# A change to a kernel

A Trainium2 kernel in raw Bass. Each change is traced through the code before it is run; then its result is given, and at the end why.

## The kernel

This version passes the check below.

~~~python
from contextlib import ExitStack
import concourse.bass as bass
from concourse import mybir
ALU = mybir.AluOpType
ACT = mybir.ActivationFunctionType
F32 = mybir.dt.float32
BF16 = mybir.dt.bfloat16
I16 = mybir.dt.int16
AX_X = mybir.AxisListType.X
P = 128
QMAX = 127.0
SMALLEST_SCALE = 1e-8
MAGIC = 12582912.0
LOW = 0x4200
PAD = 4
STEP = 14
def adaln_ffn(nc, x, x_windows, cond_ctx_bias, taps_cut, w_gate_up, w_down, out):
    N, C, L = x.shape
    BLOCK = 4 * PAD
    CI = P // BLOCK
    GROUPS = C // CI
    INTER = w_gate_up.shape[0]
    assert N == P and CI == 8 and L == 512
    KT = L // P
    JT = -(-INTER // P)
    TAIL = INTER - (JT - 1) * P
    REACH = BLOCK + 2 * PAD
    SPAN = 512 // CI
    SPANS = L // SPAN
    PER_SPAN = SPAN // BLOCK
    LEAST = 2 * PAD
    LEFT = LEAST - 2 * PAD
    WIDTH = LEFT + REACH
    SLOTS = GROUPS * SPANS
    SHARED = STEP - LEAST
    WINDOWS = (SPAN - LEAST) // STEP + 1
    CUT_WIDTH = LEAST + 2 * SHARED
    SLAB = SPANS * WINDOWS * N
    assert x_windows.shape == (GROUPS, P, SPANS, WINDOWS * N) and STEP * (WINDOWS - 1) + BLOCK == SPAN + 2 * PAD
    assert taps_cut.shape == (P, GROUPS * CI * CUT_WIDTH)
    TPG = CI * P
    TILES = C
    PIECES = ((0, 512), (512, 512), (1024, INTER - 1024))
    NP = len(PIECES)
    HALF = L // 2
    H_BUFS, SG_BUFS, HQ_BUFS, HQT_BUFS, XO_BUFS, YQ_BUFS, WDQ_BUFS = 3, 2, 2, 6, 4, 4, 2
    LAG = 4
    LATE = 8
    W_SLOTS = 10
    LAST_BY_DVE = PIECES[2][0]
    FRONT = 8
    with ExitStack() as ctx:
        def sb(name, shape, dt=F32):
            return ctx.enter_context(nc.sbuf_tensor(name, shape, dt))
        def sem(name):
            return ctx.enter_context(nc.semaphore(name))
        xq_mem = sb("xq_mem", [P, C * KT * N], BF16)
        wgu_t = sb("wgu_t", [P, 2, KT, INTER], BF16)
        wd_t = sb("wd_t", [P, JT, L], BF16)
        wd_scale_row = sb("wd_scale_row", [P, L])
        gu_scale_row = sb("gu_scale_row", [P, 2, INTER])
        sg_mem = sb("sg_mem", [P, SG_BUFS * INTER])
        slab0 = sb("slab0", [P, SLAB])
        slab1 = sb("slab1", [P, SLAB])
        y_mem = sb("y_mem", [P, CI * L])
        h_mem = sb("h_mem", [P, H_BUFS * INTER])
        hq_mem = sb("hq_mem", [P, (HQ_BUFS + HQT_BUFS) * (JT * P // 2) + 2 * L])
        yq_mem = sb("yq_mem", [P, YQ_BUFS * L], BF16)
        xo_mem = sb("xo_mem", [P, XO_BUFS * L])
        toeplitz_cut = sb("toeplitz_cut", [P, GROUPS, CI, CUT_WIDTH])
        ident = sb("ident", [P, P])
        ident_bf = sb("ident_bf", [P, P], BF16)
        small_sb = sb("small_sb", [P, N + 2 * C])
        silu_trial = sb("silu_trial", [P, 1])
        shift = sb("shift", [P, C])
        gu_max = sb("gu_max", [P, JT, 2])
        gu_scale = sb("gu_scale", [P, JT, 2])
        gu_inv = sb("gu_inv", [P, JT, 2])
        d_max = sb("d_max", [P, KT])
        d_scale = sb("d_scale", [P, KT])
        d_inv = sb("d_inv", [P, KT])
        y_part = sb("y_part", [P, 2, CI, SPANS // 2])
        y_max = sb("y_max", [P, 2, CI])
        x_scale = sb("x_scale", [P, C])
        x_inv = sb("x_inv", [P, C])
        h_max = sb("h_max", [P, C])
        h_scale = sb("h_scale", [P, C])
        h_inv = sb("h_inv", [P, C])
        slabs = [slab0[:, :].rearrange("p (b n) -> p b n", n=N), slab1[:, :].rearrange("p (b n) -> p b n", n=N)]
        def span_windows(g, i):
            return slabs[g % 2][:, WINDOWS * i:WINDOWS * (i + 1), :]
        xq_t = xq_mem[:, :].rearrange("p (g k t) -> p g k t", g=GROUPS, k=KT)
        y_early = xq_mem[:, 2 * CI * KT * N:].bitcast(F32)
        y = [(y_early if g == 1 else y_mem[:, :]).rearrange("p (c l) -> p c l", c=CI) for g in range(GROUPS)]
        yq = yq_mem[:, :].rearrange("p (c l) -> p c l", c=YQ_BUFS)
        W_WORDS = 2 * L
        W_LOW = 6
        assert W_LOW * W_WORDS <= hq_mem.shape[1] and (W_SLOTS - W_LOW) * W_WORDS <= h_mem.shape[1]
        w_in = [(hq_mem[:, W_WORDS * s:W_WORDS * (s + 1)] if s < W_LOW else
                 h_mem[:, W_WORDS * (s - W_LOW):W_WORDS * (s - W_LOW + 1)]).rearrange("p (m l) -> p m l", m=2)
                for s in range(W_SLOTS)]
        def low_half(words):
            return words.bitcast(BF16).rearrange("p (l h) -> p h l", h=2)[:, 0, :]
        W_LAST = hq_mem.shape[1] - INTER
        assert W_LAST >= W_WORDS * 5
        wd_in = [slab0[:, INTER * i:INTER * (i + 1)] for i in range(KT - 1)] + [hq_mem[:, W_LAST:]]
        HQ_WORDS = JT * P // 2
        assert 3 * INTER <= SLAB and WDQ_BUFS * HQ_WORDS <= XO_BUFS * L
        wdq = [xo_mem[:, b * HQ_WORDS:(b + 1) * HQ_WORDS].bitcast(BF16) for b in range(WDQ_BUFS)]
        h = [h_mem[:, b * INTER:(b + 1) * INTER] for b in range(H_BUFS)]
        sg = [sg_mem[:, b * INTER:(b + 1) * INTER] for b in range(SG_BUFS)]
        hq = [hq_mem[:, b * HQ_WORDS:(b + 1) * HQ_WORDS].bitcast(BF16) for b in range(HQ_BUFS)]
        hq_t = [hq_mem[:, b * HQ_WORDS:(b + 1) * HQ_WORDS].bitcast(BF16).rearrange("p (j n) -> p j n", n=P)
                for b in range(HQ_BUFS, HQ_BUFS + HQT_BUFS)]
        down_out = hq_mem[:, (HQ_BUFS + HQT_BUFS) * HQ_WORDS:].rearrange("p (b l) -> p b l", b=2)
        xo = xo_mem[:, :].rearrange("p (c l) -> p c l", c=XO_BUFS)
        assert LATE * L <= SLAB and LATE % XO_BUFS == 0
        xo_late = slab0[:, 0:LATE * L].rearrange("p (c l) -> p c l", c=LATE)
        def xo_of(i):
            return xo[:, i % XO_BUFS, :] if i < TILES - LATE else xo_late[:, i - (TILES - LATE), :]
        banks = [ctx.enter_context(nc.psum_tensor(f"bank{i}", [P, 512], F32)) for i in range(8)]
        gate_bank, up_bank, down_bank = banks[0:2], banks[2:4], banks[4:6]
        xq_bank, w_bank = gate_bank, up_bank
        def conv_bank(q):
            return banks[(6, 7, 4, 5)[q % 4] if q < FRONT else (6, 7)[q % 2]]
        def conv_before(q):
            return q - 4 if q < FRONT + 2 else q - 2
        BY_ACT = [2, 3, 4, 5] + list(range(SPANS, 2 * SPANS + 2)) + [SLOTS - 1]
        BY_DVE = [q for q in range(SLOTS) if q not in BY_ACT]
        BY_DVE_LATE = min(q for q in BY_DVE if q >= 2 * SPANS)
        def halves(bank):
            return bank[:, :].bitcast(BF16)
        small_in = sem("small_in")
        taps_in = sem("taps_in")
        span_in = [sem(f"span_in{q}") for q in range(SLOTS)]
        taps_cut_in = sem("taps_cut_in")
        w_tile_in = [sem(f"w_tile_in{s}") for s in range(W_SLOTS)]
        wd_tile_in = [sem(f"wd_tile_in{o}") for o in range(KT)]
        ident_step = sem("ident_step")
        ctx_done = sem("ctx_done")
        shift_ready = sem("shift_ready")
        conv_done = sem("conv_done")
        y_ready = sem("y_ready")
        conv_copied = sem("conv_copied")
        y_shifted = sem("y_shifted")
        taps_rest_in = sem("taps_rest_in")
        y_part_ready = sem("y_part_ready")
        y_max_ready = sem("y_max_ready")
        x_scale_ready = sem("x_scale_ready")
        x_inv_ready = sem("x_inv_ready")
        y_rounded = sem("y_rounded")
        yq_ready = sem("yq_ready")
        yq_turned = [sem(f"yq_turned{b}") for b in range(YQ_BUFS)]
        xq_turned = sem("xq_turned")
        xq_copied = sem("xq_copied")
        gu_max_ready = sem("gu_max_ready")
        gu_scale_ready = sem("gu_scale_ready")
        gu_inv_ready = sem("gu_inv_ready")
        w_rounded = sem("w_rounded")
        w_turned = sem("w_turned")
        w_copied = sem("w_copied")
        d_max_ready = sem("d_max_ready")
        d_scale_ready = sem("d_scale_ready")
        d_inv_ready = sem("d_inv_ready")
        d_rounded = sem("d_rounded")
        wdq_ready = sem("wdq_ready")
        wd_turned = [sem(f"wd_turned{b}") for b in range(WDQ_BUFS)]
        wd_row_turned = sem("wd_row_turned")
        wd_row_copied = sem("wd_row_copied")
        pad_zero = sem("pad_zero")
        gate_done = sem("gate_done")
        up_done = sem("up_done")
        gate_scaled = sem("gate_scaled")
        silu_done = sem("silu_done")
        silu_scaled = sem("silu_scaled")
        h_ready = sem("h_ready")
        h_max_ready = sem("h_max_ready")
        h_scale_ready = sem("h_scale_ready")
        h_inv_ready = sem("h_inv_ready")
        last_h_rounded = sem("last_h_rounded")
        last_hq_ready = sem("last_hq_ready")
        last_but_one_ready = sem("last_but_one_ready")
        last_ready = sem("last_ready")
        h_rounded = sem("h_rounded")
        hq_ready = sem("hq_ready")
        hq_turned = [sem(f"hq_turned{b}") for b in range(HQT_BUFS)]
        down_done = sem("down_done")
        down_scaled = sem("down_scaled")
        out_ready = sem("out_ready")
        residual_in = [sem(f"residual_in{t}") for t in range(XO_BUFS)]
        late_residuals_in = sem("late_residuals_in")
        late_stored = sem("late_stored")
        last_down_done = sem("last_down_done")
        last_down_scaled = sem("last_down_scaled")
        stored = [sem(f"stored{t}") for t in range(XO_BUFS)]
        ROW_PARTS = ((0, 4), (4, 8), (8, JT))
        XQ_USES = [("scales", 0, 0), ("scales", 0, 1), ("tokens", 0, 0), ("scales", 1, 0), ("scales", 1, 1),
                   ("scales", 2, 0), ("scales", 2, 1)]
        XQ_BANKS = [gate_bank[0], gate_bank[1], gate_bank[0], gate_bank[1], up_bank[1], down_bank[1], down_bank[0]]
        W_LATE = 6
        SCALED_BY_POOL = (2, 4, 6, JT - 1)
        BY_PE = 2
        def use(kind, part, m):
            return XQ_USES.index((kind, part, m))
        def xq_bank_of(n):
            return XQ_BANKS[n]
        def w_bank_of(j):
            return w_bank[j % 2] if j < W_LATE else down_bank[j % 2]
        SPANS_AT = {0: [10], 1: [11], 2: [12, 13], 3: [14, 15]}
        SPANS_AT.update({5 + i: [16 + i] for i in range(SPANS)})
        SPANS_AT.update({17 + i: [24 + 2 * i, 25 + 2 * i] for i in range(SPANS // 2)})
        CHANNELS_AT = {0: [2, 3], 1: [4], 2: [5], 3: [6], 4: [7]}
        CHANNELS_AT.update({first + i: [c + 2 * i, c + 2 * i + 1]
                            for first, c in ((6, CI), (13, 2 * CI), (21, 3 * CI)) for i in range(CI // 2)})
        EARLY_CHANNELS_AT = {6: CHANNELS_AT.pop(6)}
        LOADS_AT = {4: [16, 17], 5: [18], 6: [19], 7: [20], 8: [21], 9: [22], 10: [23],
                    11: [24], 12: [25], 13: [26], 14: [27], 16: [28], 17: [29], 18: [30], 19: [31]}
        DOWN_AT = {-1: [0], 0: [1], 1: [2], 2: [3]}
        DOWN_ROW_AT = 3
        def down_at(i):
            return DOWN_AT.get(i, [])
        SHIFTS_AT = {1: [9], 2: [10, 11], 3: [12, 13], 4: [14, 15], 5: [16], 6: [17], 20: [31]}
        EARLY_FOLDS_AT = {6: [15]}
        FOLDS_AT = {3: [9], 4: [11], 5: [13]}
        FOLDS_AT.update({i: [q for q in at if q % 2] for i, at in SPANS_AT.items() if at[0] >= 2 * SPANS + 2 and at[-1] % 2})
        FOLDS_AT[7] = [2 * SPANS + 1]
        FOLDS_AT.pop(20)
        GROUP_3_AT = 21
        FOLDS_AT[GROUP_3_AT] = [SLOTS - 1]
        def down_bank_of(i):
            return conv_bank(i) if TILES - 3 <= i < TILES - 1 else down_bank[i % 2]
        def conv_bank_free(engine, q):
            if q in BY_ACT:
                engine.wait_ge(conv_copied, BY_ACT.index(q) + 1)
            else:
                engine.wait_ge(y_ready, BY_DVE.index(q) + 1)
        def rows(j):
            return P if j < JT - 1 else TAIL
        block = ctx.enter_context(nc.Block())
        @block.sync
        def _(sp):
            def load_span(q):
                g, i = divmod(q, SPANS)
                if i == 0 and g == 2:
                    sp.wait_ge(wdq_ready, KT - 1)
                elif i == 0 and g == 3:
                    sp.wait_ge(conv_done, 2 * SPANS)
                sp.dma_start(span_windows(g, i).rearrange("p w n -> p (w n)"), x_windows[g, :, i, :])\
                    .then_inc(span_in[q], 16)
            def load_w(j):
                if j >= W_SLOTS:
                    sp.wait_ge(w_turned, j - W_SLOTS + 1)
                r = rows(j)
                sp.dma_start(w_in[j % W_SLOTS][0:r, :, :], w_gate_up[P * j:P * j + r, :, :])\
                    .then_inc(w_tile_in[j % W_SLOTS], 16)
            def load_w_down(o):
                if o == KT - 1:
                    sp.wait_ge(w_turned, 6)
                else:
                    sp.wait_ge(conv_done, SPANS)
                sp.dma_start(wd_in[o], w_down[P * o:P * (o + 1), :]).then_inc(wd_tile_in[o], 16)
            def turn_w_down(o):
                sp.wait_ge(wdq_ready, o + 1)
                sp.dma_start_transpose(wd_t[:, :, P * o:P * (o + 1)], wdq[o % WDQ_BUFS])\
                    .then_inc(wd_turned[o % WDQ_BUFS], 16)
            def turn_yq(n):
                g, c = divmod(n, CI)
                sp.wait_ge(yq_ready, n - BY_PE + 1)
                sp.dma_start_transpose(xq_t[:, g, :, P * c:P * (c + 1)], yq[:, n % YQ_BUFS, :])\
                    .then_inc(yq_turned[n % YQ_BUFS], 16)
            def load_residual(i):
                sp.dma_start(xo[:, i % XO_BUFS, :], x[:, i, :]).then_inc(residual_in[i % XO_BUFS], 16)
            def turn_hq(i):
                sp.wait_ge(hq_ready, i + 1)
                if i == TILES - 1:
                    sp.wait_ge(last_hq_ready, 1)
                if i >= HQT_BUFS:
                    sp.wait_ge(down_done, i - HQT_BUFS + 1)
                sp.dma_start_transpose(hq_t[i % HQT_BUFS], hq[i % HQ_BUFS]).then_inc(hq_turned[i % HQT_BUFS], 16)
            def load_late_residuals():
                sp.wait_ge(conv_done, 3 * SPANS)
                sp.dma_start(xo_late, x[:, TILES - LATE:TILES, :]).then_inc(late_residuals_in, 16)
            def store(i):
                if i < TILES - 2:
                    sp.wait_ge(out_ready, i + 1)
                else:
                    sp.wait_ge(last_but_one_ready, 1)
                sp.dma_start(out[:, i, :], xo_of(i))\
                    .then_inc(stored[i % XO_BUFS] if i < TILES - LATE else late_stored, 16)
            def store_last(half):
                cols = slice(HALF * half, HALF * (half + 1))
                sp.wait_ge(last_ready, half + 1)
                sp.dma_start(out[:, TILES - 1, cols], xo_of(TILES - 1)[:, cols]).then_inc(late_stored, 16)
            def next_residual(i):
                if XO_BUFS <= i < TILES - LATE:
                    sp.wait_ge(stored[i % XO_BUFS], 16 * (i // XO_BUFS))
                    load_residual(i)
            load_w(0)
            load_w(1)
            load_span(0)
            load_w(2)
            load_span(1)
            load_span(2)
            load_w(3)
            load_span(3)
            load_w(4)
            load_span(4)
            load_span(5)
            load_w(5)
            load_span(6)
            load_span(7)
            load_w(6)
            load_w(7)
            sp.dma_start(toeplitz_cut[:, 1, :, :].rearrange("p c o -> p (c o)"),
                         taps_cut[:, CI * CUT_WIDTH:2 * CI * CUT_WIDTH])\
                .then_inc(taps_rest_in, 16)
            load_span(SPANS)
            load_span(SPANS + 1)
            load_w(8)
            load_w(9)
            load_w(10)
            for q in range(SPANS + 2, SPANS + 4):
                load_span(q)
            for o in range(KT - 1):
                load_w_down(o)
            for q in range(SPANS + 4, 2 * SPANS):
                load_span(q)
            load_w_down(KT - 1)
            for i in range(TILES + 1):
                for o in down_at(i - 2):
                    if o < KT - 1:
                        turn_w_down(o)
                if i == 4:
                    sp.dma_start(toeplitz_cut[:, 2:, :, :].rearrange("p g c o -> p (g c o)"), taps_cut[:, 2 * CI * CUT_WIDTH:])\
                        .then_inc(taps_cut_in, 16)
                for q in LOADS_AT.get(i, []):
                    load_span(q)
                if i == LAG:
                    for b in range(WDQ_BUFS):
                        sp.wait_ge(wd_turned[b], 16 * KT // WDQ_BUFS)
                    for t in range(XO_BUFS):
                        load_residual(t)
                if i == 15:
                    load_late_residuals()
                for n in CHANNELS_AT.get(i - 1, []):
                    turn_yq(n)
                if LAG + 1 <= i < TILES:
                    store(i - LAG - 1)
                    next_residual(i - LAG - 2 + XO_BUFS)
                if i == 1:
                    sp.wait_ge(pad_zero, WDQ_BUFS + HQ_BUFS)
                if KT - 1 in down_at(i - 1):
                    turn_w_down(KT - 1)
                for n in EARLY_CHANNELS_AT.get(i, []):
                    turn_yq(n)
                if i:
                    turn_hq(i - 1)
            for i in range(TILES - LAG - 1, TILES - 1):
                store(i)
            for half in range(2):
                store_last(half)
            for b in range(XO_BUFS):
                sp.wait_ge(stored[b], 16 * ((TILES - LATE) // XO_BUFS))
            sp.wait_ge(late_stored, 16 * (LATE + 1))
        @block.gpsimd
        def _(pool):
            pool.memset(ident[:, :], 0.0).then_inc(ident_step, 1)
            pool.memset(ident_bf[:, :], 0.0).then_inc(ident_step, 1)
            pool.wait_ge(ident_step, 2)
            for m in (ident, ident_bf):
                pool.affine_select(out=m[:, :], in_=m[:, :], compare_op=ALU.not_equal, fill=1.0, base=0,
                                   pattern=[[-1, P]], channel_multiplier=1).then_inc(ident_step, 1)
            def scale_w(j, n):
                assert j in SCALED_BY_POOL
                r = rows(j)
                pool.wait_ge(gu_max_ready, j + n)
                pool.tensor_scalar(gu_scale[0:r, j:j + n, :], gu_max[0:r, j:j + n, :], 1.0 / QMAX, SMALLEST_SCALE,
                                   ALU.mult, ALU.max).then_inc(gu_scale_ready, n)
            def round_w(j):
                r = rows(j)
                pool.wait_ge(gu_inv_ready, j + 1)
                for m in range(2):
                    wj = w_in[j % W_SLOTS][0:r, m, :]
                    last = pool.tensor_scalar(wj, wj, gu_inv[0:r, j, m:m + 1], MAGIC + LOW, ALU.mult, ALU.add)
                last.then_inc(w_rounded, 1)
            def convert_down(o):
                pool.wait_ge(d_rounded, o + 1)
                if o >= WDQ_BUFS:
                    pool.wait_ge(wd_turned[o % WDQ_BUFS], 16 * (o // WDQ_BUFS))
                pool.tensor_scalar(wdq[o % WDQ_BUFS][:, 0:INTER], wd_in[o], -MAGIC, 1.0, ALU.add, ALU.mult)\
                    .then_inc(wdq_ready, 1)
            def convert_y(n):
                g, c = divmod(n, CI)
                pool.wait_ge(y_rounded, n + 1)
                if n >= BY_PE + YQ_BUFS:
                    pool.wait_ge(yq_turned[n % YQ_BUFS], 16 * ((n - BY_PE) // YQ_BUFS))
                pool.tensor_scalar(yq[:, n % YQ_BUFS, :], y[g][:, c, :], -MAGIC, 1.0, ALU.add, ALU.mult)\
                    .then_inc(yq_ready, 1)
            for b in range(WDQ_BUFS):
                pool.memset(wdq[b][:, INTER:JT * P], 0.0).then_inc(pad_zero, 1)
            def shift_span(q):
                g, i = divmod(q, SPANS)
                span = y[g][:, :, SPAN * i:SPAN * (i + 1)]
                pool.wait_ge(shift_ready, 1)
                pool.wait_ge(conv_copied, BY_ACT.index(q) + 1)
                pool.tensor_tensor(span, span, shift[:, CI * g:CI * (g + 1)].unsqueeze(2).broadcast_to([P, CI, SPAN]),
                                   ALU.add).then_inc(y_shifted, 1)
            round_w(0)
            round_w(1)
            scale_w(2, 2)
            shift_span(2)
            shift_span(3)
            round_w(2)
            shift_span(4)
            shift_span(5)
            scale_w(4, 2)
            for j in range(3, 6):
                round_w(j)
            scale_w(6, 1)
            for j in range(6, JT - 1):
                round_w(j)
            scale_w(JT - 1, 1)
            round_w(JT - 1)
            def scale_silu(i, p):
                at, n = PIECES[p]
                s = sg[i % SG_BUFS][:, at:at + n]
                if i == 0:
                    pool.wait_ge(xq_copied, use("scales", p, 1) + 1)
                pool.wait_ge(silu_done, NP * i + p + 1)
                pool.tensor_tensor(s, s, gu_scale_row[:, 1, at:at + n], ALU.mult).then_inc(silu_scaled, 1)
            def add_residual(i):
                if i < TILES - LATE:
                    pool.wait_ge(residual_in[i % XO_BUFS], 16 * (i // XO_BUFS + 1))
                else:
                    pool.wait_ge(late_residuals_in, 16)
                pool.wait_ge(down_scaled, i + 1)
                pool.tensor_tensor(xo_of(i), xo_of(i), down_out[:, i % 2, :], ALU.add).then_inc(out_ready, 1)
            for i in range(TILES):
                if i != 1:
                    scale_silu(i, 0)
                if i >= LAG + 1:
                    add_residual(i - LAG - 1)
                scale_silu(i, 1)
                if i == 0:
                    pool.wait_ge(w_turned, JT)
                    for b in range(HQ_BUFS):
                        pool.memset(hq[b][:, INTER:JT * P], 0.0).then_inc(pad_zero, 1)
                    shift_span(8)
                for o in down_at(i - 1):
                    convert_down(o)
                for n in EARLY_CHANNELS_AT.get(i, []):
                    convert_y(n)
                scale_silu(i, 2)
                if i == 0:
                    scale_silu(1, 0)
                for n in CHANNELS_AT.get(i, []):
                    convert_y(n)
                for q in SHIFTS_AT.get(i, []):
                    shift_span(q)
            for i in range(TILES - LAG - 1, TILES - 2):
                add_residual(i)
        @block.scalar
        def _(act):
            act.dma_start(small_sb[:, :], cond_ctx_bias).then_inc(small_in, 16)
            act.dma_start(toeplitz_cut[:, 0, :, :].rearrange("p c o -> p (c o)"), taps_cut[:, 0:CI * CUT_WIDTH]).then_inc(taps_in, 16)
            act.wait_ge(small_in, 16)
            act.activation(silu_trial[:, :], small_sb[:, 0:1], ACT.Silu)
            def copy_span(q):
                g, i = divmod(q, SPANS)
                if i == 0 and g == 2:
                    act.wait_ge(yq_ready, CI - BY_PE)
                    act.wait_ge(xq_turned, use("tokens", 0, 0) + 1)
                act.wait_ge(conv_done, q + 1)
                act.activation(y[g][:, :, SPAN * i:SPAN * (i + 1)],
                               conv_bank(q)[:, :].rearrange("p (c l) -> p c l", c=CI), ACT.Copy).then_inc(conv_copied, 1)
            def round_y(n):
                g, c = divmod(n, CI)
                yc = y[g][:, c, :]
                act.wait_ge(x_inv_ready, g + 1)
                act.activation(yc, yc, ACT.Copy, bias=MAGIC + (LOW if n < BY_PE else 0), scale=x_inv[:, n:n + 1])\
                    .then_inc(y_rounded, 1)
            def round_down(o):
                act.wait_ge(d_inv_ready, o + 1)
                act.activation(wd_in[o], wd_in[o], ACT.Copy, bias=MAGIC, scale=d_inv[:, o:o + 1])\
                    .then_inc(d_rounded, 1)
            def copy_gate_up(j):
                r = rows(j)
                act.wait_ge(w_turned, j + 1)
                src = w_bank_of(j)[:, :].bitcast(I16).rearrange("p (m k r) -> p m k r", m=2, k=KT)
                act.activation(wgu_t[:, :, :, P * j:P * j + r].rearrange("p m k r -> p (m k) r"),
                               src[:, :, :, 0:r].rearrange("p m k r -> p (m k) r"), ACT.Copy, bias=-float(LOW))\
                    .then_inc(w_copied, 1)
            def copy_xq(n):
                kind, part, m = XQ_USES[n]
                act.wait_ge(xq_turned, n + 1)
                bank = xq_bank_of(n)
                if kind == "scales":
                    first, last = P * ROW_PARTS[part][0], min(P * ROW_PARTS[part][1], INTER)
                    act.activation(gu_scale_row[:, m, first:last], bank[:, 0:last - first], ACT.Copy).then_inc(xq_copied, 1)
                else:
                    act.activation(xq_t[:, 0, :, 2 * P * m:2 * P * (m + 1)],
                                   bank[:, :].bitcast(I16).rearrange("p (k t) -> p k t", k=KT), ACT.Copy,
                                   bias=-float(LOW)).then_inc(xq_copied, 1)
            def copy_down_row():
                act.wait_ge(wd_row_turned, 1)
                act.activation(wd_scale_row[:, :], down_bank[1][:, :], ACT.Copy).then_inc(wd_row_copied, 1)
            copy_span(2)
            copy_span(3)
            copy_gate_up(0)
            copy_gate_up(1)
            copy_span(4)
            copy_span(5)
            copy_xq(0)
            copy_xq(1)
            copy_gate_up(2)
            copy_gate_up(3)
            round_y(0)
            round_y(1)
            copy_gate_up(4)
            copy_xq(2)
            copy_gate_up(5)
            copy_gate_up(6)
            copy_gate_up(7)
            copy_xq(3)
            def silu(i, p):
                at, n = PIECES[p]
                s = sg[i % SG_BUFS][:, at:at + n]
                act.wait_ge(gate_scaled, NP * i + p + 1)
                act.activation(s, s, ACT.Silu, scale=x_scale[:, i:i + 1]).then_inc(silu_done, 1)
            def round_h(i):
                hi = h[i % H_BUFS][:, LAST_BY_DVE if i == TILES - 1 else 0:]
                act.wait_ge(h_inv_ready, i + 1)
                act.activation(hi, hi, ACT.Copy, bias=MAGIC, scale=h_inv[:, i:i + 1]).then_inc(h_rounded, 1)
            def convert_h(i):
                act.wait_ge(h_rounded, i + 1)
                if i >= HQ_BUFS:
                    act.wait_ge(hq_turned[(i - HQ_BUFS) % HQT_BUFS], 16 * ((i - HQ_BUFS) // HQT_BUFS + 1))
                first = LAST_BY_DVE if i == TILES - 1 else 0
                act.activation(hq[i % HQ_BUFS][:, first:INTER], h[i % H_BUFS][:, first:], ACT.Copy, bias=-MAGIC)\
                    .then_inc(hq_ready, 1)
            silu(0, 0)
            copy_xq(4)
            copy_span(8)
            copy_gate_up(8)
            silu(0, 1)
            copy_gate_up(9)
            copy_span(9)
            copy_gate_up(10)
            copy_xq(5)
            for o in down_at(-1):
                round_down(o)
            copy_xq(6)
            for i in range(TILES):
                if i > 1:
                    silu(i, 0)
                if i:
                    silu(i, 1)
                if i == DOWN_ROW_AT + 1:
                    copy_down_row()
                for o in down_at(i - 1) if i else []:
                    round_down(o)
                if i == TILES - 1:
                    silu(i, 2)
                if i:
                    round_h(i - 1)
                for n in EARLY_CHANNELS_AT.get(i, []):
                    round_y(n)
                if i < TILES - 1:
                    silu(i, 2)
                if i == 0:
                    silu(1, 0)
                if i == GROUP_3_AT:
                    convert_h(i - 1)
                for n in CHANNELS_AT.get(i, []):
                    round_y(n)
                for q in SPANS_AT.get(i, []):
                    if q in BY_ACT:
                        copy_span(q)
                if i and i != GROUP_3_AT:
                    convert_h(i - 1)
            round_h(TILES - 1)
            convert_h(TILES - 1)
        @block.vector
        def _(dve):
            def scale_of(top, scale, top_ready, scale_ready, n):
                dve.wait_ge(top_ready, n)
                dve.tensor_scalar(scale, top, 1.0 / QMAX, SMALLEST_SCALE, ALU.mult, ALU.max).then_inc(scale_ready, 1)
            def inverse_of(scale, inv, scale_ready, inv_ready, n):
                dve.wait_ge(scale_ready, n)
                dve.reciprocal(inv, scale).then_inc(inv_ready, 1)
            def weights_top(j):
                r = rows(j)
                dve.wait_ge(w_tile_in[j % W_SLOTS], 16 * (j // W_SLOTS + 1))
                dve.tensor_reduce(gu_max[0:r, j, :], w_in[j % W_SLOTS][0:r, :, :], AX_X, ALU.max,
                                  apply_absolute_value=True).then_inc(gu_max_ready, 1)
            def weights_scale(j, n):
                assert j not in SCALED_BY_POOL
                r = rows(j)
                dve.wait_ge(gu_max_ready, j + n)
                dve.tensor_scalar(gu_scale[0:r, j:j + n, :], gu_max[0:r, j:j + n, :], 1.0 / QMAX, SMALLEST_SCALE,
                                  ALU.mult, ALU.max).then_inc(gu_scale_ready, n)
            def weights_inverse(j, n):
                r = rows(j)
                dve.wait_ge(gu_scale_ready, j + n)
                dve.reciprocal(gu_inv[0:r, j:j + n, :], gu_scale[0:r, j:j + n, :]).then_inc(gu_inv_ready, n)
            def weights_down(o):
                dve.wait_ge(wd_tile_in[o], 16)
                dve.tensor_reduce(d_max[:, o:o + 1], wd_in[o], AX_X, ALU.max,
                                  apply_absolute_value=True).then_inc(d_max_ready, 1)
                scale_of(d_max[:, o:o + 1], d_scale[:, o:o + 1], d_max_ready, d_scale_ready, o + 1)
                inverse_of(d_scale[:, o:o + 1], d_inv[:, o:o + 1], d_scale_ready, d_inv_ready, o + 1)
            def add_shift(q):
                g, i = divmod(q, SPANS)
                if q == BY_DVE_LATE or (i == 0 and g == 3):
                    dve.wait_ge(yq_ready, CI * (1 if g == 2 else 3) - BY_PE)
                    dve.wait_ge(xq_turned, use("tokens", 0, 0) + 1)
                dve.wait_ge(conv_done, q + 1)
                dve.tensor_tensor(y[g][:, :, SPAN * i:SPAN * (i + 1)],
                                  conv_bank(q)[:, :].rearrange("p (c l) -> p c l", c=CI),
                                  shift[:, CI * g:CI * (g + 1)].unsqueeze(2).broadcast_to([P, CI, SPAN]),
                                  ALU.add).then_inc(y_ready, 1)
            def fold_y(q):
                g, i = divmod(q, SPANS)
                if q in BY_ACT:
                    dve.wait_ge(y_shifted, BY_ACT.index(q) + 1)
                else:
                    dve.wait_ge(y_ready, BY_DVE.index(q) + 1)
                dve.tensor_reduce(y_part[:, g % 2, :, i // 2:i // 2 + 1], y[g][:, :, SPAN * (i - 1):SPAN * (i + 1)],
                                  AX_X, ALU.max, apply_absolute_value=True).then_inc(y_part_ready, 1)
            def group_top(g):
                dve.wait_ge(y_part_ready, SPANS // 2 * (g + 1))
                dve.tensor_reduce(y_max[:, g % 2, :], y_part[:, g % 2, :, :], AX_X, ALU.max).then_inc(y_max_ready, 1)
            def group_scale(g):
                scale_of(y_max[:, g % 2, :], x_scale[:, CI * g:CI * (g + 1)], y_max_ready, x_scale_ready, g + 1)
            def group_inverse(g):
                cols = slice(CI * g, CI * (g + 1))
                inverse_of(x_scale[:, cols], x_inv[:, cols], x_scale_ready, x_inv_ready, g + 1)
            weights_top(0)
            dve.wait_ge(small_in, 16)
            dve.wait_ge(ctx_done, 1)
            dve.tensor_tensor(shift[:, :], xq_bank[0][:, 0:C], small_sb[:, N + C:N + 2 * C],
                              ALU.add).then_inc(shift_ready, 1)
            weights_top(1)
            weights_scale(0, 2)
            weights_inverse(0, 2)
            weights_top(2)
            dve.wait_ge(shift_ready, 1)
            add_shift(0)
            add_shift(1)
            weights_top(3)
            fold_y(1)
            weights_inverse(2, 2)
            weights_top(4)
            fold_y(3)
            weights_top(5)
            fold_y(5)
            weights_inverse(4, 2)
            add_shift(6)
            add_shift(7)
            fold_y(7)
            group_top(0)
            group_scale(0)
            group_inverse(0)
            weights_top(6)
            weights_inverse(6, 1)
            weights_top(7)
            weights_scale(7, 1)
            weights_inverse(7, 1)
            weights_top(8)
            weights_top(9)
            weights_scale(8, 2)
            weights_inverse(8, 2)
            def scale_gate(i, p):
                at, n = PIECES[p]
                if i == 0:
                    dve.wait_ge(xq_copied, use("scales", p, 1) + 1)
                if i >= SG_BUFS:
                    dve.wait_ge(h_ready, NP * (i - SG_BUFS) + p + 1)
                dve.wait_ge(gate_done, NP * i + p + 1)
                dve.tensor_tensor(sg[i % SG_BUFS][:, at:at + n], gate_bank[(NP * i + p) % 2][:, 0:n], gu_scale_row[:, 0, at:at + n],
                                  ALU.mult).then_inc(gate_scaled, 1)
            def multiply_up(i, p):
                at, n = PIECES[p]
                if i >= H_BUFS:
                    dve.wait_ge(hq_ready, i - H_BUFS + 1)
                dve.wait_ge(up_done, NP * i + p + 1)
                dve.wait_ge(silu_scaled, NP * i + p + 1)
                dve.scalar_tensor_tensor(h[i % H_BUFS][:, at:at + n], up_bank[(NP * i + p) % 2][:, 0:n], x_scale[:, i:i + 1],
                                         sg[i % SG_BUFS][:, at:at + n], ALU.mult, ALU.mult).then_inc(h_ready, 1)
            def token_scales(i):
                one = slice(i, i + 1)
                dve.wait_ge(h_ready, NP * (i + 1))
                dve.tensor_reduce(h_max[:, one], h[i % H_BUFS], AX_X, ALU.max, apply_absolute_value=True)\
                    .then_inc(h_max_ready, 1)
                scale_of(h_max[:, one], h_scale[:, one], h_max_ready, h_scale_ready, i + 1)
                inverse_of(h_scale[:, one], h_inv[:, one], h_scale_ready, h_inv_ready, i + 1)
            def scale_down(i):
                if i == 0:
                    dve.wait_ge(wd_row_copied, 1)
                if i >= 2:
                    dve.wait_ge(out_ready, i - 1)
                dve.wait_ge(down_done, i + 1)
                dve.scalar_tensor_tensor(down_out[:, i % 2, :], down_bank_of(i)[:, :], h_scale[:, i:i + 1],
                                         wd_scale_row[:, :], ALU.mult, ALU.mult).then_inc(down_scaled, 1)
            def folds(spans):
                for q in spans:
                    fold_y(q)
                    if q % SPANS == SPANS - 1:
                        group_top(q // SPANS)
                        group_scale(q // SPANS)
                        group_inverse(q // SPANS)
            for i in range(TILES):
                scale_gate(i, 0)
                if i:
                    multiply_up(i - 1, 2)
                else:
                    weights_top(JT - 1)
                scale_gate(i, 1)
                if i == 0:
                    weights_inverse(JT - 1, 1)
                if i == TILES - 1:
                    scale_gate(i, 2)
                if i == 1:
                    multiply_up(i, 0)
                if i:
                    token_scales(i - 1)
                else:
                    for o in down_at(-1):
                        weights_down(o)
                folds(EARLY_FOLDS_AT.get(i, []))
                if i == 0:
                    for o in down_at(0):
                        weights_down(o)
                if i != 1:
                    multiply_up(i, 0)
                if i == 0:
                    multiply_up(i, 1)
                if LAG < i < TILES - 1:
                    scale_down(i - LAG)
                if i < TILES - 1:
                    scale_gate(i, 2)
                for q in SPANS_AT.get(i, []):
                    if q in BY_DVE:
                        add_shift(q)
                if i:
                    multiply_up(i, 1)
                folds(FOLDS_AT.get(i, []))
                if i == LAG:
                    scale_down(0)
                for o in down_at(i) if i else []:
                    weights_down(o)
            def last_quantize():
                i = TILES - 1
                hi = h[i % H_BUFS][:, 0:LAST_BY_DVE]
                dve.wait_ge(h_inv_ready, i + 1)
                dve.tensor_scalar(hi, hi, h_inv[:, i:i + 1], MAGIC, ALU.mult, ALU.add).then_inc(last_h_rounded, 1)
                dve.wait_ge(hq_turned[(i - HQ_BUFS) % HQT_BUFS], 16 * ((i - HQ_BUFS) // HQT_BUFS + 1))
                dve.wait_ge(last_h_rounded, 1)
                dve.tensor_scalar(hq[i % HQ_BUFS][:, 0:LAST_BY_DVE], hi, -MAGIC, 1.0, ALU.add, ALU.mult).then_inc(last_hq_ready, 1)
            multiply_up(TILES - 1, 2)
            token_scales(TILES - 1)
            last_quantize()
            for i in range(TILES - LAG - 1, TILES - 1):
                scale_down(i)
            def finish_last_but_one():
                i = TILES - 2
                dve.wait_ge(late_residuals_in, 16)
                dve.wait_ge(down_scaled, i + 1)
                dve.tensor_tensor(xo_of(i), xo_of(i), down_out[:, i % 2, :], ALU.add).then_inc(last_but_one_ready, 1)
            finish_last_but_one()
            def finish_last(half):
                i = TILES - 1
                cols = slice(HALF * half, HALF * (half + 1))
                part = sg[(i - 1) % SG_BUFS][:, cols]
                dve.wait_ge(last_down_done, half + 1)
                dve.scalar_tensor_tensor(part, gate_bank[half][:, 0:HALF], h_scale[:, i:i + 1],
                                         wd_scale_row[:, cols], ALU.mult, ALU.mult).then_inc(last_down_scaled, 1)
                dve.wait_ge(last_down_scaled, half + 1)
                dve.tensor_tensor(xo_of(i)[:, cols], xo_of(i)[:, cols], part, ALU.add).then_inc(last_ready, 1)
            for half in range(2):
                finish_last(half)
        @block.tensor
        def _(pe):
            def conv_span(q):
                g, i = divmod(q, SPANS)
                pe.wait_ge(span_in[q], 16)
                if i == 0 and g < 3:
                    pe.wait_ge((taps_in, taps_rest_in, taps_cut_in)[g], 16)
                if q >= 4:
                    conv_bank_free(pe, conv_before(q))
                out_span = conv_bank(q)[:, :].rearrange("p (c l) -> p c l", c=CI)
                for k in range(WINDOWS):
                    lo, hi = max(STEP * k - SHARED, 0), min(STEP * (k + 1), SPAN)
                    tap = 0 if k else SHARED
                    last = pe.matmul(out_span[:, :, lo:hi], span_windows(g, i)[:, k, :],
                                     toeplitz_cut[:, g, :, tap:tap + hi - lo],
                                     start=(k == 0), stop=(k == WINDOWS - 1), skip_group_check=True)
                last.then_inc(conv_done, 1)
            def turn_gate_up(j):
                r = rows(j)
                pe.wait_ge(w_rounded, j + 1)
                if W_LATE <= j < W_LATE + 2:
                    conv_bank_free(pe, FRONT - 2 + j - W_LATE)
                elif j >= 2:
                    pe.wait_ge(w_copied, j - 1)
                dst = halves(w_bank_of(j)).rearrange("p (m k r) -> p m k r", m=2, k=KT)
                for m in range(2):
                    for k in range(KT):
                        last = pe.transpose(dst[:, m, k, 0:r], low_half(w_in[j % W_SLOTS][0:r, m, P * k:P * (k + 1)]),
                                            ident_bf[0:r, 0:r])
                last.then_inc(w_turned, 1)
            def spread(bank, column, n):
                for t in range(n):
                    last = pe.transpose(bank[:, P * t:P * (t + 1)], column(t).broadcast_to([P, P]), ident[:, :])
                return last
            def turn_xq(n):
                kind, part, m = XQ_USES[n]
                if n >= use("scales", 2, 0):
                    pe.wait_ge(w_copied, JT - 1 + n - use("scales", 2, 0))
                elif xq_bank_of(n) is up_bank[1]:
                    pe.wait_ge(w_copied, W_LATE)
                elif n >= 2:
                    pe.wait_ge(xq_copied, n - 1)
                elif n == 0:
                    pe.wait_ge(shift_ready, 1)
                bank = xq_bank_of(n)
                if kind == "scales":
                    first, last = ROW_PARTS[part]
                    pe.wait_ge(gu_scale_ready, last)
                    for j in range(first, last):
                        r = rows(j)
                        turned = pe.transpose(bank[:, P * (j - first):P * (j - first) + r],
                                              gu_scale[0:r, j, m:m + 1].broadcast_to([r, P]), ident[0:r, 0:r])
                    turned.then_inc(xq_turned, 1)
                else:
                    pe.wait_ge(y_rounded, BY_PE)
                    dst = halves(bank).rearrange("p (k c n) -> p k c n", k=KT, c=2)
                    for k in range(KT):
                        for c in range(2):
                            last = pe.transpose(dst[:, k, c, :], low_half(y[0][:, c, P * k:P * (k + 1)]),
                                                ident_bf[:, :])
                    last.then_inc(xq_turned, 1)
            def turn_down_row():
                pe.wait_ge(d_scale_ready, KT)
                pe.wait_ge(xq_copied, use("scales", 2, 0) + 1)
                spread(down_bank[1], lambda t: d_scale[:, t:t + 1], KT).then_inc(wd_row_turned, 1)
            def run_empty(n):
                for _ in range(n):
                    pe.matmul(conv_bank(9)[:, 0:P], ident_bf[:, :], ident_bf[:, :], start=True, stop=True)
            pe.wait_ge(ident_step, 4)
            run_empty(24)
            pe.wait_ge(small_in, 16)
            pe.matmul(xq_bank[0][:, 0:C], small_sb[:, 0:N], small_sb[:, N:N + C], start=True, stop=True)\
                .then_inc(ctx_done, 1)
            run_empty(22)
            for q in range(4):
                conv_span(q)
            turn_gate_up(0)
            turn_gate_up(1)
            conv_span(4)
            conv_span(5)
            turn_xq(0)
            turn_xq(1)
            conv_span(6)
            conv_span(7)
            turn_gate_up(2)
            turn_gate_up(3)
            conv_span(8)
            turn_gate_up(4)
            turn_gate_up(5)
            turn_xq(2)
            conv_span(9)
            turn_gate_up(6)
            turn_xq(3)
            turn_gate_up(7)
            def gate_or_up(i, m, p):
                bank, done, free = ((gate_bank, gate_done, gate_scaled), (up_bank, up_done, h_ready))[m]
                at, cols = PIECES[p]
                n = NP * i + p
                if n >= 2:
                    pe.wait_ge(free, n - 1)
                elif m:
                    pe.wait_ge(w_copied, W_LATE - 1 + n)
                    if n == 1:
                        pe.wait_ge(xq_copied, use("scales", 1, 1) + 1)
                else:
                    pe.wait_ge(xq_copied, use(("tokens", "scales")[n], n, 0) + 1)
                    pe.wait_ge(w_copied, ROW_PARTS[p][1])
                if n == 2:
                    pe.wait_ge(w_copied, JT)
                g, c = divmod(i, CI)
                for k in range(KT):
                    last = pe.matmul(bank[n % 2][:, 0:cols], xq_t[:, g, k, P * c:P * (c + 1)],
                                     wgu_t[:, m, k, at:at + cols], start=(k == 0), stop=(k == KT - 1))
                last.then_inc(done, 1)
            def down(i):
                pe.wait_ge(hq_turned[i % HQT_BUFS], 16 * (i // HQT_BUFS + 1))
                if i == 0:
                    for b in range(WDQ_BUFS):
                        pe.wait_ge(wd_turned[b], 16 * KT // WDQ_BUFS)
                    pe.wait_ge(xq_copied, use("scales", 2, 1) + 1)
                elif i == 1:
                    pe.wait_ge(wd_row_copied, 1)
                elif i < TILES - 3:
                    pe.wait_ge(down_scaled, i - 1)
                else:
                    conv_bank_free(pe, SLOTS - 1)
                for j in range(JT):
                    r = rows(j)
                    last = pe.matmul(down_bank_of(i)[:, :], hq_t[i % HQT_BUFS][0:r, j, :], wd_t[0:r, j, :],
                                     start=(j == 0), stop=(j == JT - 1))
                last.then_inc(down_done, 1)
            for i in range(TILES):
                if i >= BY_PE:
                    pe.wait_ge(yq_turned[i % YQ_BUFS], 16 * ((i - BY_PE) // YQ_BUFS + 1))
                gate_or_up(i, 0, 0)
                if i == 0:
                    turn_xq(4)
                    gate_or_up(i, 1, 0)
                gate_or_up(i, 0, 1)
                if i:
                    gate_or_up(i, 1, 0)
                if i == 0:
                    turn_gate_up(8)
                    gate_or_up(i, 1, 1)
                    turn_gate_up(9)
                    conv_span(10)
                    turn_gate_up(10)
                    turn_xq(5)
                if LAG < i < TILES - 1:
                    down(i - LAG)
                if i:
                    for q in SPANS_AT.get(i, []):
                        conv_span(q)
                gate_or_up(i, 0, 2)
                if i == 0:
                    turn_xq(6)
                else:
                    gate_or_up(i, 1, 1)
                if i in (LAG, TILES - 1):
                    down(i - LAG)
                gate_or_up(i, 1, 2)
                if i == DOWN_ROW_AT:
                    turn_down_row()
            for i in range(TILES - LAG, TILES - 1):
                down(i)
            def down_last(half):
                i = TILES - 1
                if half == 0:
                    pe.wait_ge(hq_turned[i % HQT_BUFS], 16 * (i // HQT_BUFS + 1))
                    pe.wait_ge(gate_scaled, NP * TILES)
                for j in range(JT):
                    r = rows(j)
                    last = pe.matmul(gate_bank[half][:, 0:HALF], hq_t[i % HQT_BUFS][0:r, j, :],
                                     wd_t[0:r, j, HALF * half:HALF * (half + 1)], start=(j == 0), stop=(j == JT - 1))
                last.then_inc(last_down_done, 1)
            for half in range(2):
                down_last(half)
def kernel(x, cond_128, fside_S_0, L0_cond_weight, L0_cond_c_weight, L0_ffn_w_gate, L0_ffn_w_up, L0_ffn_w_down):
    import numpy as np
    import concourse.bacc as bacc
    from concourse.bass_utils import run_bass_kernel_spmd
    n, c, length = np.shape(x)
    ci = np.shape(L0_cond_weight)[1]
    step = 128 // ci
    blocks = length // step + 1
    x_wide = np.zeros((n, c, blocks * step), np.asarray(x).dtype)
    x_wide[:, :, PAD:PAD + length] = x
    spans = length // 64
    windows = (64 - 2 * PAD) // STEP + 1
    x_windows = np.stack([x_wide[:, :, 64 * i + STEP * k:64 * i + STEP * k + step] for i in range(spans) for k in range(windows)])
    x_windows = np.ascontiguousarray(x_windows.reshape(spans, windows, n, c // ci, ci, step)[..., ::-1]
                                     .transpose(3, 4, 5, 0, 1, 2).reshape(c // ci, ci * step, spans, windows * n))
    taps = np.asarray(L0_cond_weight).transpose(1, 0, 2)[:, :, ::-1]
    reach = step + 2 * PAD
    spaced = np.zeros((ci, c, reach), taps.dtype)
    spaced[:, :, 0:taps.shape[2]] = taps
    taps_wide = np.zeros((ci, c * reach + step - 1), taps.dtype)
    taps_wide[:, step - 1:] = spaced.reshape(ci, -1)
    taps_wide = np.ascontiguousarray(np.lib.stride_tricks.sliding_window_view(taps_wide, c * reach, axis=1)
                                     .reshape(ci * step, c * reach))
    shared = STEP - 2 * PAD
    taps_cut = np.ascontiguousarray(taps_wide.reshape(ci, step, c // ci, ci, reach)
                                    [:, :, :, :, 2 * PAD - shared:4 * PAD + shared])
    taps_cut[:, STEP:, :, :, 0:shared] = 0
    taps_cut = taps_cut.reshape(ci * step, -1)
    arrays = {
        "x": np.ascontiguousarray(x),
        "x_windows": x_windows,
        "cond_ctx_bias": np.concatenate((np.asarray(cond_128).T, np.asarray(L0_cond_c_weight).T,
                                         np.broadcast_to(np.asarray(fside_S_0), (128, c))), axis=1),
        "taps_cut": taps_cut,
        "w_gate_up": np.stack((np.asarray(L0_ffn_w_gate), np.asarray(L0_ffn_w_up)), axis=1),
        "w_down": np.ascontiguousarray(L0_ffn_w_down),
    }
    nc = bacc.Bacc("TRN2", target_bir_lowering=False, num_devices=1)
    args = [nc.dram_tensor(n, a.shape, mybir.dt.from_np(a.dtype), kind="ExternalInput").ap() for n, a in arrays.items()]
    out = nc.dram_tensor("out", arrays["x"].shape, F32, kind="ExternalOutput").ap()
    adaln_ffn(nc, *args, out)
    r = run_bass_kernel_spmd(nc, [arrays], core_ids=[0])
    return r.results[0]["out"]
~~~

## The check

Each version is built for the chip and then run in the instruction-level simulator with its race detector on. The run must end, and the outputs must be finite and agree with the reference within bounds. A version can fail by a data race, a semaphore race, a deadlock, NaN or inf, wrong values, a read of memory that it has not written, or a refusal by the build. The simulator fills memory that was never written with NaN and refuses most reads of bytes that still belong to an earlier tile.

## Change 1, to the kernel above

~~~diff
--- before.py
+++ after.py
@@ -173,6 +173,7 @@
         gate_scaled = sem("gate_scaled")
         silu_done = sem("silu_done")
         silu_scaled = sem("silu_scaled")
+        last_silu_scaled = sem("last_silu_scaled")
         h_ready = sem("h_ready")
         h_max_ready = sem("h_max_ready")
         h_scale_ready = sem("h_scale_ready")
@@ -450,7 +451,8 @@
                     convert_down(o)
                 for n in EARLY_CHANNELS_AT.get(i, []):
                     convert_y(n)
-                scale_silu(i, 2)
+                if i < TILES - 1:
+                    scale_silu(i, 2)
                 if i == 0:
                     scale_silu(1, 0)
                 for n in CHANNELS_AT.get(i, []):
@@ -559,10 +561,10 @@
                     copy_down_row()
                 for o in down_at(i - 1) if i else []:
                     round_down(o)
+                if i:
+                    round_h(i - 1)
                 if i == TILES - 1:
                     silu(i, 2)
-                if i:
-                    round_h(i - 1)
                 for n in EARLY_CHANNELS_AT.get(i, []):
                     round_y(n)
                 if i < TILES - 1:
@@ -684,7 +686,10 @@
                 if i >= H_BUFS:
                     dve.wait_ge(hq_ready, i - H_BUFS + 1)
                 dve.wait_ge(up_done, NP * i + p + 1)
-                dve.wait_ge(silu_scaled, NP * i + p + 1)
+                if i == TILES - 1 and p == NP - 1:
+                    dve.wait_ge(last_silu_scaled, 1)
+                else:
+                    dve.wait_ge(silu_scaled, NP * i + p + 1)
                 dve.scalar_tensor_tensor(h[i % H_BUFS][:, at:at + n], up_bank[(NP * i + p) % 2][:, 0:n], x_scale[:, i:i + 1],
                                          sg[i % SG_BUFS][:, at:at + n], ALU.mult, ALU.mult).then_inc(h_ready, 1)
             def token_scales(i):
@@ -718,13 +723,13 @@
                 scale_gate(i, 1)
                 if i == 0:
                     weights_inverse(JT - 1, 1)
-                if i == TILES - 1:
-                    scale_gate(i, 2)
                 if i == 1:
                     multiply_up(i, 0)
                 if i:
                     token_scales(i - 1)
-                else:
+                if i == TILES - 1:
+                    scale_gate(i, 2)
+                if i == 0:
                     for o in down_at(-1):
                         weights_down(o)
                 folds(EARLY_FOLDS_AT.get(i, []))
@@ -757,6 +762,12 @@
                 dve.wait_ge(hq_turned[(i - HQ_BUFS) % HQT_BUFS], 16 * ((i - HQ_BUFS) // HQT_BUFS + 1))
                 dve.wait_ge(last_h_rounded, 1)
                 dve.tensor_scalar(hq[i % HQ_BUFS][:, 0:LAST_BY_DVE], hi, -MAGIC, 1.0, ALU.add, ALU.mult).then_inc(last_hq_ready, 1)
+            def last_scale_silu():
+                at, n = PIECES[NP - 1]
+                s = sg[(TILES - 1) % SG_BUFS][:, at:at + n]
+                dve.wait_ge(silu_done, NP * TILES)
+                dve.tensor_tensor(s, s, gu_scale_row[:, 1, at:at + n], ALU.mult).then_inc(last_silu_scaled, 1)
+            last_scale_silu()
             multiply_up(TILES - 1, 2)
             token_scales(TILES - 1)
             last_quantize()
~~~

### Trace

1. The diff, hunk by hunk.
 - A new semaphore `last_silu_scaled`.
 - gpsimd: `scale_silu(i, 2)` is skipped for i = TILES-1. This touches `sg`, `gu_scale_row` and `silu_scaled`.
 - scalar: at i = TILES-1, `round_h(i - 1)` now comes before `silu(i, 2)`. This touches `h`, `sg`, `h_rounded` and `silu_done`.
 - vector, `multiply_up`: the last piece of the last tile waits on `last_silu_scaled` instead of `silu_scaled`.
 - vector loop: at i = TILES-1, `scale_gate(i, 2)` moves behind `token_scales(i - 1)`, and the old `else` becomes `if i == 0`.
 - vector tail: new `last_scale_silu()` ahead of `multiply_up(TILES - 1, 2)`. It multiplies `sg[31 % 2]` by `gu_scale_row[:, 1, ...]`.

2. Numbers. CI = 8, SPAN = 64 and SPANS = 8. Conv spans reach `SLOTS - 1`, which `LOADS_AT` gives as 31, so SLOTS = 32, GROUPS = 4 and TILES = C = 32. The last tile is i = 31, using `sg[1]` and `h[1]`; tile 30 uses `sg[0]` and `h[0]`. NP = 3, so piece index n = 3i + p runs to 95. The value of INTER is not printed; `PIECES[2]` and the row parts agree on columns 1024 to INTER.

3. Semaphore space. Per-slot lists are 32 + 10 + 4 + 4 + 2 + 6 + 4 + 4 = 66, and the single names come to about 70. One more stays below the 256 on the core, of which some are reserved.

4. Count of `silu_scaled`. Pool runs (0,0), (0,1), (0,2), (1,0), then (1,1), (1,2), (2,0) and so on, in index order. A middle trip, i = 10, gives 31, 32, 33 as before. At i = 31 it gives 94 and 95 and stops. Does anyone still wait for 96? The only waiter is `multiply_up`, which asks `NP * i + p + 1`. (31,0) asks 94, (31,1) asks 95, and (31,2) takes the new branch. Nothing asks for 96.

5. Count of `last_silu_scaled`. One increment, in `last_scale_silu`; one wait for 1, by the instruction after it. The name starts at 0 and has no second increment, so only that increment can meet the wait.

6. Data into `last_scale_silu`. The bytes are `sg[1]`, columns 1024 to INTER. DVE writes them in `scale_gate(31, 2)`, raising `gate_scaled` to 96. ACT waits `gate_scaled` for 96 in `silu(31, 2)`, rewrites them in place and raises `silu_done`. ACT issues the silus in index order, each adding 1, 96 in all, so `dve.wait_ge(silu_done, NP * TILES)` demands every one, the last included. The DVE read and in-place write therefore follow the ACT write. Pool no longer touches this piece for tile 31. Its earlier touch was tile 29, ordered by `silu_scaled` before `multiply_up(29, 2)`, which raised `h_ready` to 90; `scale_gate(31, 2)` waits for exactly 3 · 29 + 2 + 1 = 90.

7. Is `gu_scale_row[:, 1, 1024:]` visible to DVE, which formerly read only row 0? ACT writes it in `copy_xq(6)`, use ("scales", 2, 1). `scale_gate(0, 2)` on DVE waits `xq_copied` for `use("scales", 2, 1) + 1` = 7, reached only after `copy_xq(6)`. The read at the tail comes long after that wait, and nothing rewrites the row.

8. Operand rules. `tensor_tensor` takes two SBUF fp32 inputs, both starting at partition 0, and writes SBUF. Equal start quadrants keep it clear of the two-input hang. In-place output equals its input exactly, with no shifted overlap.

9. Same-engine read after write. The skill's Vector page says the DRAIN does not make a dependent DVE read safe without a semaphore. `multiply_up(31, 2)` reads `sg[1]` written by the new instruction, and `dve.wait_ge(last_silu_scaled, 1)` stands between. That wait is what makes the pair legal.

10. Could the new order deadlock? DVE at i = 31: `scale_gate(31,0)`, `multiply_up(30,2)`, `scale_gate(31,1)`, `token_scales(30)`, `scale_gate(31,2)`, `multiply_up(31,0)`, `multiply_up(31,1)`, then `last_scale_silu`.
 - `token_scales(30)` waits `h_ready` 93 and then its own max and scale semaphores, all from DVE instructions already issued.
 - `scale_gate(31,2)` waits `gate_done` 96. PE's gate piece 95 waits `gate_scaled` 94, from `scale_gate(31,0)`; before it PE runs up piece 93, waiting `h_ready` 92, from `multiply_up(30,1)`. No DVE item behind the wait is needed.
 - ACT: `silu(31,0)`, `silu(31,1)`, `round_h(30)` (`h_inv_ready` 31, from `token_scales(30)`), `silu(31,2)` (`gate_scaled` 96, the next DVE item). DVE between these waits nothing from ACT.

11. The rest of that chain. `multiply_up(31,0)` needs `silu_scaled` 94: Pool runs `scale_silu(31,0)` after `silu(31,0)`. `multiply_up(31,1)` needs 95: Pool first does `add_residual(26)`, needing `down_scaled` 27, from `scale_down(26)` on DVE at i = 30. `silu(31,1)` precedes `round_h(30)` on ACT. Up piece 94 needs `h_ready` 93 and up piece 95 needs 94, given by `multiply_up(31,0)`; PE's `down(27)` between them needs `down_scaled` 26 and the turn of tile 27, both earlier. `last_scale_silu` needs only ACT. The graph runs forward.

12. `round_h(30)` moved earlier on ACT: it rewrites `h[0]` after `h_inv_ready` 31, which comes after the reduce of `h[0]` through the scale semaphores. `multiply_up(31, ·)` writes `h[1]`, guarded by `hq_ready` 29. `convert_h(30)` stays behind `silu(31,2)` and its wait on `h_rounded` 31 holds.

13. Waits lost with Pool's removed call: Pool's wait for `silu_done` 96. After the loop it goes to `add_residual(27)`, which waits `late_residuals_in` and `down_scaled` 28; the bytes are `xo_late` and `down_out`, each covered there. Does anything on DVE lean on the dropped `silu_scaled` 96? `finish_last` writes `sg[0]`, whose last Pool writes (tile 30) were ordered through `silu_scaled` 93, awaited by `multiply_up(30,2)`. That cover remains.

14. PSUM. `down_last` writes the gate banks after `gate_scaled` 96, still the final gate read. `last_scale_silu` touches no bank. The `if i == 0` rewrite runs `weights_down` in the same place as the old `else`.

15. Weighing. The arithmetic is the same fp32 product on another engine, in the same sequence. The riskiest new access is the DVE in-place product over `sg[1]`, closed by `dve.wait_ge(silu_done, NP * TILES)` before it and `dve.wait_ge(last_silu_scaled, 1)` after it. No fault was found; a pass is expected.

Verdict before the run: it passes the check (chance of passing: 95 in 100).

### Result

The version passed the check. It also gave the right result on a Trainium2 chip.

## Why change 1 passed

A near version failed with a data race:

~~~text
RaceCondition: Single-core race (core 0)
READ(d_max) without proper synchronization with prior op WRITE(d_max) which is DVE instruction #52, but this READ is only synchronized with DVE instructions through #50.
Prior Instruction I-1480 : DVE TensorReduce wait:S[wd_tile_in0]>=16 out=[dt.float32@d_max_set:[[4, 128], [1, 1]]] in=[dt.float32@slab0_set:[[5120, 128], [1, 1376]]] op=AluOpType.max axis=AxisListType.X apply_absolute_value=True  update:S[d_max_ready]++1
[cut]
~~~

From that version to this one:

~~~diff
--- before.py
+++ after.py
@@ -730,5 +730,5 @@
                 if i == TILES - 1:
                     scale_gate(i, 2)
-                else:
+                if i == 0:
                     for o in down_at(-1):
                         weights_down(o)
~~~

The easiest place to break was the `else:` under the old `if i:` in the DVE loop. Once `scale_gate(i, 2)` moved below `token_scales(i - 1)` under `if i == TILES - 1:`, an `else:` left there would bind to that test. This version writes `if i == 0:`, so `weights_down(0)` from `down_at(-1)` still runs once.

The near version had that `else:`. By the code, `weights_down(0)` then ran for every i from 0 to 30. Its waits are absolute: `scale_of` waits `d_max_ready` for `o + 1` = 1, which the first call already meets. A repeated call rewrites `d_max[:, 0:1]` and reads it with a wait that an older increment satisfies. The message fits: the unsynchronised READ of `d_max` follows DVE #52, a TensorReduce waiting `wd_tile_in0`, but is ordered only through #50. That the pair belongs to a repeated call, the first at i = 1, is likely; the message names no trip.

The deciding rule comes from the code, and the Trainium skill supports it: a dependent DVE read needs a semaphore wait or an explicit drain, since the automatic DRAIN after each DVE op does not make it safe. The moved product is held by `dve.wait_ge(silu_done, NP * TILES)` and `dve.wait_ge(last_silu_scaled, 1)`.

The trace in hindsight. The forecast was right. Step 14 decided it: "The `if i == 0` rewrite runs `weights_down` in the same place as the old `else`". It did not spell out what an `else:` bound to the new test would do.

Step 3 is false: "the single names come to about 70". The code has 55 before the change and 56 after, so with the 66 in lists the total is 122, still below the 256 on the core, of which some are reserved.

The pass, in the simulator and with a right result on the chip, agrees with steps 6, 9 and 10 on the moved product and the absence of a hang. No step rested on a left-out line.

To carry over. When a new `if` is put between an `if` and its `else`, check which test the `else` now binds to. If a block then runs on more loop trips, compare its fixed semaphore thresholds with increments from earlier trips.
